# A change to a kernel

A Trainium2 kernel in raw Bass. Each change is traced through the code before it is run; then its result is given, and at the end why.

## The inputs

The reference program's inputs, by name, type and shape:

~~~text
x: float32 [4, 256, 256]
ctx_512: float32 [4, 256, 64]
g_xattn: float32 [1]
g_ffn: float32 [1]
L0_xattn_W: float32 [1, 128]
L0_xattn_b: float32 [1]
L0_ffn_w_router: float32 [256, 32]
L0_ffn_corr_bias: float32 [32]
L0_ffn_gate_w: float32 [32, 256, 176]
L0_ffn_up_w: float32 [32, 256, 176]
L0_ffn_down_w: float32 [32, 176, 256]
L0_ffn_sh_gate_w: float32 [256, 352]
L0_ffn_sh_up_w: float32 [256, 352]
L0_ffn_sh_down_w: float32 [352, 256]
~~~

## The kernel

This version passes the check below. Parts that the changes do not touch are left out, as marked.

~~~python
import math
from contextlib import ExitStack
import concourse.bass as bass
from concourse import mybir
F32 = mybir.dt.float32
BF16 = mybir.dt.bfloat16
I32 = mybir.dt.int32
ALU = mybir.AluOpType
ACT = mybir.ActivationFunctionType
X = mybir.AxisListType.X
P = 128
P_ASEM = 0.6
EPS = 1e-5
TOPK = 6
GROUPS = 8
TOPK_GROUPS = 4
ROUND = 16
XRING = 8
YRING = ROUND
SUMS = 3
ABSENT = -3.0e38
CHOSEN = 3.0e38
BARRED = -1.0e30
def gated_xattn_moe(nc, x, ctx, g_xattn, g_ffn, w_adj, b_adj, w_router, corr_bias, gate_w, up_w, down_w,
                    sh_gate_w, sh_up_w, sh_down_w, out):
    B, N, H = x.shape
    D = ctx.shape[2]
    E, _, M = gate_w.shape
    T = B * N
    J = T // P
    HALVES = N // P
    K = H // P
    I = 2
    MI = M // I
    MS = sh_gate_w.shape[1]
    CHUNKS = [slice(c, min(c + P, MS)) for c in range(0, MS, P)]
    C = len(CHUNKS)
    PER = E // GROUPS
    PAIRS = T * TOPK
    TILES = (PAIRS - E) // P + E
    ROUNDS = -(-TILES // ROUND)
    LEAST = -(-PAIRS // (P * ROUND)) - 1
    ROW = H + E + 1
    PAIR = 2 * T + P
    HOME = PAIR // 4
    GROUP = J // B
    JH = J // 2
    REST = 16 * (J - JH) * TOPK
    BATCH = E // 8
    FETCH = {t: t - XRING + (t > XRING) for t in range(XRING, 2 * ROUND)}
    SEGS = 3
    SOON = E - BATCH
    FLOW = 3
    GUARDS = 8
    AHEAD = 6
    INTO = [s % SUMS for s in range(ROUND - 4)] + [0, 1, 0, 1]
    LEFT = sorted(range(SUMS), key=lambda i: max(s for s in range(ROUND) if INTO[s] == i))
    PLACED = [range(0, GROUP), range(GROUP, JH), range(JH, J)]
    with ExitStack() as stack:
        def sb(name, shape, dt=F32):
            return stack.enter_context(nc.sbuf_tensor(name, shape, dt))
        def bank(name):
            return stack.enter_context(nc.psum_tensor(name, [P, 512], F32))
        def sem(name):
            return stack.enter_context(nc.semaphore(name))
        rows_dram = nc.dram_tensor("rows_dram", [E // 2 * PAIR + P, ROW], F32, kind="Internal").ap()
        sums_dram = [nc.dram_tensor(f"sum{i}_dram", [T + P, H], F32, kind="Internal").ap() for i in range(SUMS)]
        wgu = sb("wgu", [P, E, 2, K, M])
        wd = sb("wd", [MI, E, I, H])
        sgate = sb("sgate", [P, K, MS])
        sup = sb("sup", [P, K, MS])
        sdown = sb("sdown", [P, C, H])
        xs = sb("xs", [P, J, H])
# ... lines 74 to 77 left out
        ctxT = xnT[0:D, 0, :]
        xg_own = sb("xg", [P, XRING - JH, ROW])
        xg = [xg_own[:, i, :] for i in range(XRING - JH)] + [rows[:, j, :] for j in range(JH)]
        ident = sb("ident", [P, P])
        before = sb("before", [P, P], BF16)
        ones = sb("ones", [P, P], BF16)
        region = sb("region", [P, E])
        expert = sb("expert", [P, E])
        iota_i = sb("iota_i", [P, P], I32)
        sign = sb("sign", [P, E])
        part_f = sb("part_f", [P, 1])
        zeros = sb("zeros", [P, ROW])
        dump_f = sb("dump_f", [P, 1])
        half_f = sb("half_f", [P, 1])
        wij = sb("wij", [D, 2])
        wj_wide = sb("wj_wide", [D, P])
        badj = sb("badj", [P, 1])
        gates = sb("gates", [P, 2])
        tg = sb("tg", [P, 2])
        kx = sb("kx", [P, 2])
        cb = sb("cb", [P, E])
        wr = sb("wr", [P, K, E])
        stats = sb("stats", [P, J, 6])
        mv = sb("mv", [P, J, 2])
        rstd = sb("rstd", [P, J])
        rstd2 = sb("rstd2", [P, J])
        power = sb("power", [P, J])
        xa = sb("xa", [P, J])
        xc = sb("xc", [P, J])
        sib = sb("sib", [P, J])
        scores = sb("scores", [P, J, E])
        gkey = sb("gkey", [P, J, GROUPS + 8 - TOPK_GROUPS])
        gmark = sb("gmark", [P, J, GROUPS + 8 - TOPK_GROUPS])
# ... lines 111 to 149 left out
        y = ([xnT[:, k, s * H:(s + 1) * H] for k in range(K) for s in range(T // H)]
             + [w[:, :, :].rearrange("p j e -> p (j e)")[:, 0:H] for w in (scores, chosen, key, mark)]
             + [rows[:, j, 0:H] for j in range(JH, J)])
        ON_ROWS = YRING - (J - JH)
        late = wgu[:, E - BATCH:E, :, :, :].rearrange("p e g k m -> p (e g k m)")
        sh = late[:, 0:2 * C * GROUP * P].rearrange("p (a c t) -> p a c t", a=2, c=C)
        work = late[:, 2 * C * GROUP * P:2 * C * GROUP * P + 4 * H].rearrange("p (a c) -> p a c", a=4)
        ctx_sb = work[:, 0:2, :].rearrange("p a (b d) -> p (a b) d", d=D)
        sig = work
        sfc = comb
        pair = chosen[:, :, :].rearrange("p j e -> p (j e)").rearrange("p (a b) -> p a b", a=4)
        sums = [wgu[:, i * 4:i * 4 + 3, :, :, :].rearrange("p e g k m -> p (e g k m)")[:, 0:J * H].rearrange("p (j c) -> p j c", c=H)
                for i in range(SUMS)]
        pX = [bank(f"pX{i}") for i in range(2)]
        pG = [bank(f"pG{i}") for i in range(2)]
        pH = [bank(f"pH{i}") for i in range(2)]
        pY = [bank(f"pY{i}") for i in range(2)]
        sj_banks = [pG[0], pG[1], pY[0], pY[1]]
        si_banks, warm_bank = pX, pH[1]
        pos_banks = [pH[0][:, 2 * P:4 * P], pH[0], pH[1]]
        count_bank = pH[1][:, 4 * E:6 * E]
        tiles_bank, limit_bank = pH[0][0:2, 0:P], pH[0][:, P:2 * P]
        s_xin = [sem(f"s_xin{b}") for b in range(B)]
        s_ctx, s_wadj, s_gates, s_cb, s_wr, s_shw = (sem(n) for n in
            ("s_ctx", "s_wadj", "s_gates", "s_cb", "s_wr", "s_shw"))
        s_expw = [sem(f"s_expw{i}_{part}") for i in range(8) for part in range(3)]
        s_ready = sem("s_ready")
        s_const, s_clear = sem("s_const"), sem("s_clear")
        s_guard = [sem(f"s_guard{i}") for i in range(GUARDS)]
        s_dve, s_pool, s_table = sem("s_dve"), sem("s_pool"), sem("s_table")
        s_tanh, s_ctxT, s_ctxTc, s_wide, s_sj, s_sib = (sem(n) for n in
            ("s_tanh", "s_ctxT", "s_ctxTc", "s_wide", "s_sj", "s_sib"))
        s_var, s_rstd, s_sig, s_x1 = sem("s_var"), sem("s_rstd"), sem("s_sig"), sem("s_x1")
        s_xn, s_xnT, s_xnTc, s_logit, s_score = (sem(n) for n in ("s_xn", "s_xnT", "s_xnTc", "s_logit", "s_score"))
        s_chosen, s_pos, s_slot, s_tile_of, s_tableT, s_tiles = (sem(n) for n in
            ("s_chosen", "s_pos", "s_slot", "s_tile_of", "s_tableT", "s_tiles"))
        s_scat, s_rest, s_placed = sem("s_scat"), sem("s_rest"), sem("s_placed")
        s_shg, s_shs, s_shh, s_shy, s_shyc = (sem(n) for n in ("s_shg", "s_shs", "s_shh", "s_shy", "s_shyc"))
        s_gu, s_silu, s_h, s_hT, s_hTc, s_y, s_yc = (sem(n) for n in
            ("s_gu", "s_silu", "s_h", "s_hT", "s_hTc", "s_y", "s_yc"))
        s_xT, s_xTc, s_taken = sem("s_xT"), sem("s_xTc"), sem("s_taken")
        s_go, s_passed = sem("s_go"), sem("s_passed")
        s_load = [sem(f"s_load{i}") for i in range(XRING)]
        s_add = [sem(f"s_add{i}") for i in range(YRING)]
        s_sums = [[sem(f"s_sum{i}_{b}") for b in range(B)] for i in range(SUMS)]
        s_fin, s_out = sem("s_fin"), sem("s_out")
        x_rows = x.rearrange("b (h p) c -> p (b h) c", p=P)
        out_rows = out.rearrange("b (h p) c -> p (b h) c", p=P)
        block = stack.enter_context(nc.Block())
        def load_last(eng):
            return eng.value_load(last_i[0:1, 0:1], min_val=LEAST - 1, max_val=ROUNDS - 2) + 1
        def load(eng, t, s, all_placed=False):
            v = eng.value_load(tiles[1:2, bass.ds(t, 1)], min_val=0, max_val=4 * (E // 2 * PAIR - P) + SEGS - 1)
# ... lines 203 to 216 left out
        def _(sp):
            def weights_there(n):
                sp.wait_ge(s_expw[n], 16)
                if n % 3 == 2:
                    sp.sem_inc(s_ready, BATCH)
            sp.dma_start(ctx_sb, ctx.rearrange("b (h p) d -> p (b h) d", p=P)).then_inc(s_ctx, 16)
            for b in range(B):
                sp.dma_start(xs[:, b * HALVES:(b + 1) * HALVES, :],
                             x_rows[:, b * HALVES:(b + 1) * HALVES, :]).then_inc(s_xin[b], 16)
            sp.dma_start(cb[:, :], corr_bias.partition_broadcast(P)).then_inc(s_cb, 16)
            sp.dma_start(wr[:, :, :], w_router.rearrange("(p k) e -> p k e", k=K)).then_inc(s_wr, 16)
            sp.dma_start(sgate[:, :, :], sh_gate_w.rearrange("(p k) m -> p k m", k=K)).then_inc(s_shw, 16)
            sp.dma_start(sup[:, :, :], sh_up_w.rearrange("(p k) m -> p k m", k=K)).then_inc(s_shw, 16)
            for i, c in enumerate(CHUNKS):
                sp.dma_start(sdown[0:c.stop - c.start, i, :], sh_down_w[c, :]).then_inc(s_shw, 16)
            def weights(i, part):
                n = 3 * i + part
                if n >= FLOW:
                    weights_there(n - FLOW)
                es = slice(i * BATCH, (i + 1) * BATCH)
                if part == 0:
                    sp.dma_start(wd[:, es, :, :].rearrange("p e i c -> p e (i c)"),
# ... lines 239 to 248 left out
            sp.wait_ge(s_tiles, 1)
            sp.wait_ge(s_scat, 16 * JH * TOPK)
            for t in range(XRING // 2, XRING):
                load(sp, t, t)
# ... lines 253 to 255 left out
            def guard(i):
                es = slice(i * E // 2 // GUARDS, (i + 1) * E // 2 // GUARDS)
                if i >= 2:
                    sp.wait_ge(s_guard[i - 2], 16)
                sp.dma_start(rows_dram[0:E // 2 * PAIR, :].rearrange("(e q) c -> q e c", q=PAIR)[T:T + P, es, :],
                             zeros[:, :].unsqueeze(1).to_broadcast([P, E // 2 // GUARDS, ROW])).then_inc(s_guard[i], 16)
            sp.wait_ge(s_const, 3)
            for n in range(24 - FLOW, 24):
# ... lines 264 to 271 left out
            with sp.Fori(2, ROUNDS) as i:
                with sp.If(i < last + 1):
                    for s in range(ROUND):
                        load(sp, i * ROUND + s, s, all_placed=True)
            sp.wait_ge(s_gu, last * ROUND + ROUND)
            sp.sem_inc(s_passed, 1)
            for i in LEFT:
# ... lines 279 to 281 left out
                for b in range(B):
                    js = slice(b * HALVES, (b + 1) * HALVES)
                    sp.dma_start(sums[i][:, js, :],
                                 sums_dram[i][0:T, :].rearrange("(j p) c -> p j c", p=P)[:, js, :]).then_inc(s_sums[i][b], 16)
# ... lines 286 to 291 left out
        def _(pool):
            made = [0]
            def chain(ins):
                made[0] += 1
                ins.then_inc(s_pool, 1)
                pool.wait_ge(s_pool, made[0])
            def number(to, pattern, base, channel):
                n = math.prod(size for _, size in pattern)
                chain(pool.iota(iota_i[0:to.shape[0], 0:n], pattern=pattern, base=base, channel_multiplier=channel))
                chain(pool.tensor_copy(to, iota_i[0:to.shape[0], 0:n]))
            chain(pool.memset(ident[:, :], 0.0))
            pool.affine_select(out=ident[:, :], in_=ident[:, :], compare_op=ALU.not_equal, fill=1.0,
                               base=0, pattern=[[-1, P]], channel_multiplier=1).then_inc(s_const, 1)
            pool.memset(power[:, :], -0.5)
            pool.memset(ones[:, :], 1.0)
            chain(pool.memset(before[:, :], 0.0))
            pool.affine_select(out=before[:, :], in_=before[:, :], compare_op=ALU.is_ge, fill=1.0,
                               base=0, pattern=[[-1, P]], channel_multiplier=1).then_inc(s_const, 1)
            number(part_f[:, :], [[0, 1]], 0, 1)
            number(dump_f[:, :], [[0, 1]], T, 1)
            number(region[:, :], [[PAIR, E // 2], [P + 1, 2]], T, 0)
            number(sign[:, :], [[0, E // 2], [2, 2]], -1, 0)
            number(expert[:, :], [[1, E]], 0, 0)
            number(round_at[:, :], [[ROUND, ROUNDS - 2]], 2 * ROUND, 0)
            chain(pool.iota(iota_i[:, :], pattern=[[1, P]], base=0, channel_multiplier=0))
            chain(pool.memset(zeros[:, :], 0.0))
            pool.iota(rows[:, :, H + E:ROW].bitcast(I32).rearrange("p j o -> p (j o)"), pattern=[[P, J]], base=0,
                      channel_multiplier=1).then_inc(s_const, 1)
            for i, g in enumerate((slice(0, GROUP), slice(GROUP, J))):
                pool.wait_ge(s_var, i + 1)
                pool.tensor_tensor(out=rstd[:, g], in0=rstd[:, g], in1=power[:, g], op=ALU.pow).then_inc(s_rstd, 1)
            def second_rstd(b):
                g = slice(b * GROUP, (b + 1) * GROUP)
                pool.wait_ge(s_var, b + 3)
                pool.tensor_tensor(out=rstd2[:, g], in0=rstd2[:, g], in1=power[:, g], op=ALU.pow).then_inc(s_rstd, 1)
            for b in range(2):
                second_rstd(b)
            for i in range(SUMS):
                pool.dma_start(sums_dram[i].rearrange("(j p) c -> p j c", p=P),
                               zeros[:, 0:H].unsqueeze(1).to_broadcast([P, J + 1, H])).then_inc(s_clear, 16)
            def place(j, k):
                done = s_scat if j < JH else s_rest
                pool.indirect_dma_start(rows_dram[:, :], bass.IndirectOffsetOnAxis(ap=row_i[:, j, k:k + 1], axis=0),
                                        rows[:, j, :], None).then_inc(done, 16)
            def add(t, s, i):
                prior = [n for n in range(-ROUND, s) if INTO[n % ROUND] == INTO[s]][-1]
                if isinstance(t, int) and prior < 0:
                    pool.wait_ge(s_clear, 16 * SUMS)
                else:
                    pool.wait_ge(s_add[prior % ROUND], 16 * i + (16 if prior >= 0 else 0))
                pool.wait_ge(s_yc, t + 1)
                pool.sem_inc(s_go, 1)
                pool.indirect_dma_start(sums_dram[INTO[s]][:, :], bass.IndirectOffsetOnAxis(ap=idx[:, s:s + 1], axis=0),
                                        y[s], None, compute_op=ALU.add).then_inc(s_add[s], 16)
            for j in range(JH):
                pool.wait_ge(s_slot, 1 + [j in js for js in PLACED].index(True))
                for k in range(TOPK):
                    place(j, k)
                    if j == 0 and k in (1, 3):
                        second_rstd(2 + k // 2)
            pool.wait_ge(s_slot, 3)
            pool.sem_inc(s_placed, 1)
            for j in range(JH, J):
                for k in range(TOPK):
                    place(j, k)
            pool.wait_ge(s_rest, REST)
            pool.sem_inc(s_placed, 1)
            for t in range(ROUND):
                add(t, t, 0)
            last = load_last(pool)
            with pool.Fori(1, ROUNDS) as i:
                with pool.If(i < last + 1):
                    for s in range(ROUND):
                        add(i * ROUND + s, s, i)
        @block.scalar
        def _(act):
            for c in range(2):
                act.dma_start(wij[:, c:c + 1], w_adj[:, c * D:(c + 1) * D].rearrange("o d -> d o")).then_inc(s_wadj, 16)
            act.dma_start(gates[:, 0:1], g_xattn.partition_broadcast(P)).then_inc(s_gates, 16)
            act.dma_start(gates[:, 1:2], g_ffn.partition_broadcast(P)).then_inc(s_gates, 16)
            act.dma_start(badj[:, :], b_adj.partition_broadcast(P)).then_inc(s_gates, 16)
            act.wait_ge(s_wadj, 32)
            nc.scalar.activation(tg[0:D, :], wij[:, :], ACT.Silu).then_inc(s_table, 1)
            act.wait_ge(s_table, 1)
            for c in range(2):
                act.wait_ge(s_ctxT, c + 1)
                nc.scalar.activation(ctxT[:, c * 512:(c + 1) * 512], pX[c][0:D, :], ACT.Copy).then_inc(s_ctxTc, 1)
            act.wait_ge(s_gates, 48)
            nc.scalar.activation(tg[:, :], gates[:, :], ACT.Tanh).then_inc(s_tanh, 1)
            def sigmoid(j):
                nc.scalar.activation(xs[:, j, :], xs[:, j, :], ACT.Identity, scale=xa[:, j:j + 1],
                                     bias=xc[:, j:j + 1]).then_inc(s_sig, 1)
                if j % HALVES == 0:
                    act.wait_ge(s_sj, j // HALVES + (2 if j < JH else 3))
                if j >= 4:
                    act.wait_ge(s_x1, j - 3)
                nc.scalar.activation(sig[:, j % 4, :], sj_banks[j // HALVES][:, 0:N], ACT.Tanh,
                                     bias=sib[:, j:j + 1], scale=0.5).then_inc(s_sig, 1)
            def copy_xnT(b):
                for j in range(b * GROUP, (b + 1) * GROUP):
                    act.wait_ge(s_xnT, j + 1)
                    nc.scalar.activation(xnT[:, :, j * P:(j + 1) * P],
                                         pX[j % 2][:, 0:K * P].rearrange("p (k t) -> p k t", k=K),
                                         ACT.Copy).then_inc(s_xnTc, 1)
            def score(b):
                act.wait_ge(s_logit, b + 1)
                nc.scalar.activation(scores[:, b * GROUP:(b + 1) * GROUP, :].rearrange("p j e -> p (j e)"),
                                     pH[b % 2][:, 0:GROUP * E], ACT.Tanh, scale=0.5).then_inc(s_score, 1)
            def shared_silu(u):
                b, c = u // C, u % C
                m = CHUNKS[c].stop - CHUNKS[c].start
                act.wait_ge(s_shg, u + 1)
                if b >= 2:
                    act.wait_ge(s_shy, (b - 1) * GROUP)
                nc.scalar.activation(sh[0:m, b % 2, c, :], pG[u % 2][0:m, 0:GROUP * P], ACT.Silu).then_inc(s_shs, 1)
            for j in range(4):
                if j % GROUP == 0:
                    act.wait_ge(s_sib, j // GROUP + 1)
                sigmoid(j)
            copy_xnT(0)
            sigmoid(4)
            score(0)
            sigmoid(5)
            copy_xnT(1)
            shared_silu(0)
            sigmoid(6)
            score(1)
            sigmoid(7)
            for u in (1, 2, 3):
                shared_silu(u)
            copy_xnT(2)
            score(2)
            shared_silu(4)
            copy_xnT(3)
            score(3)
            for u in range(5, 12):
                shared_silu(u)
            def copy_xT(t, par):
                act.wait_ge(s_xT, t + 1)
                nc.scalar.activation(xT[:, par, :, :].rearrange("p k t -> p (k t)"), pX[par][:, 0:K * P],
                                     ACT.Copy).then_inc(s_xTc, 1)
            def silu(t, par):
                act.wait_ge(s_gu, t + 1)
                nc.scalar.activation(sg[:, par, :], pG[par][:, 0:M], ACT.Silu).then_inc(s_silu, 1)
            def scale_y(t, s, reused, i):
                act.wait_ge(s_y, t + 1)
                act.wait_ge(s_taken, t + 1)
                if reused:
                    act.wait_ge(s_add[s], i * 16)
                if s >= ON_ROWS and not reused:
                    act.wait_ge(s_placed, 2)
                nc.scalar.activation(y[s], pY[s % 2][:, 0:H], ACT.Copy, scale=wt[:, s:s + 1]).then_inc(s_yc, 1)
            act.wait_ge(s_tiles, 1)
            act.wait_ge(s_scat, 16 * JH * TOPK)
            for t in range(XRING // 2):
                load(act, t, t)
            copy_xT(0, 0)
            copy_xT(1, 1)
            silu(0, 0)
            def turn(i, s, left=ROUND, old=2, fetch=()):
                t = i * ROUND + s
                if left > 2:
                    copy_xT(t + 2, s % 2)
                if left > 1:
                    silu(t + 1, (s + 1) % 2)
                for n in fetch:
                    load(act, n, n % ROUND)
                if s:
                    scale_y(t - 1, s - 1, old > 0, i)
                elif old:
                    scale_y(t - 1, ROUND - 1, old > 1, i - 1)
            for i in range(2):
                for s in range(ROUND):
                    turn(i, s, left=2 * ROUND, old=i, fetch=[n for n in FETCH if FETCH[n] == i * ROUND + s])
            last = load_last(act)
            with act.Fori(2, ROUNDS - 1) as i:
                with act.If(i < last):
                    for s in range(ROUND):
                        turn(i, s, left=2 * ROUND)
            for s in range(ROUND):
                turn(last, s, ROUND - s)
            scale_y(last * ROUND + (ROUND - 1), ROUND - 1, True, last)
        @block.tensor
        def _(pe):
            def keep_busy(n):
                for _ in range(n):
                    nc.tensor.matmul(warm_bank[:, 0:P], ident[:, :], ident[:, :], start=True, stop=True)
            pe.wait_ge(s_const, 1)
            keep_busy(6)
            pe.wait_ge(s_ctx, 16)
            for j in range(J):
                ins = nc.tensor.transpose(pX[j // 4][0:D, (j % 4) * P:(j % 4 + 1) * P], ctx_sb[:, j, :], ident[:, :])
                if j % 4 == 3:
                    ins.then_inc(s_ctxT, 1)
            pe.wait_ge(s_wadj, 32)
            pe.wait_ge(s_wide, 1)
            for c in range(2):
                pe.wait_ge(s_ctxTc, c + 1)
                for j in range(c * JH, (c + 1) * JH):
                    ins = nc.tensor.matmul(si_banks[c][:, j:j + 1], ctxT[:, j * P:(j + 1) * P], wij[:, 0:1], start=True, stop=True)
                ins.then_inc(s_sj, 1)
                for b in range(c * B // 2, (c + 1) * B // 2):
                    nc.tensor.matmul(sj_banks[b][:, 0:N], wj_wide[:, :],
                                     ctxT[:, b * N:(b + 1) * N], start=True, stop=True).then_inc(s_sj, 1)
            keep_busy(10)
            def router(b):
                js = range(b * GROUP, (b + 1) * GROUP)
                for j in js:
                    pe.wait_ge(s_xn, j + 1)
                    if j >= 2:
                        pe.wait_ge(s_xnTc, j - 1)
                    for k in range(K):
                        ins = nc.tensor.transpose(pX[j % 2][:, k * P:(k + 1) * P], xn[:, j, :].rearrange("t (p k) -> t k p", k=K)[:, k, :], ident[:, :])
                    ins.then_inc(s_xnT, 1)
                if b >= 2:
                    pe.wait_ge(s_score, b - 1)
                for j in js:
                    pe.wait_ge(s_xnTc, j + 1)
                    for k in range(K):
                        ins = nc.tensor.matmul(pH[b % 2][:, (j % GROUP) * E:(j % GROUP + 1) * E],
                                               xnT[:, k, j * P:(j + 1) * P], wr[:, k, :], start=(k == 0), stop=(k == K - 1))
                ins.then_inc(s_logit, 1)
            def places(b):
# ... lines 515 to 518 left out
                place = pos_banks[b][:, 0:many * E]
                nc.tensor.matmul(place, before[:, :], mine.rearrange("p j e -> p (j e)"), start=True, stop=False)
                for j in range(js.start):
                    nc.tensor.matmul(place.rearrange("p (j e) -> p j e", e=E), ones[:, :],
                                     chosen_b[:, j:j + 1, :].to_broadcast([P, many, E]), start=False, stop=False)
                for d in range(1, many):
                    ins = nc.tensor.matmul(pos_banks[b][:, d * E:many * E], ones[:, :],
                                           mine[:, 0:many - d, :].rearrange("p j e -> p (j e)"),
                                           start=False, stop=(d == many - 1))
                if b == 2:
                    for i, blocks in enumerate((JH, J)):
                        for j in range(blocks):
                            ins = nc.tensor.matmul(count_bank[:, i * E:(i + 1) * E], ones[:, :], chosen_b[:, j, :],
                                                   start=(j == 0), stop=(j == blocks - 1))
                ins.then_inc(s_pos, 1)
            def shared_gate_up(u):
                b, c = u // C, CHUNKS[u % C]
                m = c.stop - c.start
                if u < 2:
                    pe.wait_ge(s_sig, 4 * (u + 1))
                else:
                    pe.wait_ge(s_shh, u - 1)
                for i, w in enumerate((sgate, sup)):
                    for k in range(K):
                        ins = nc.tensor.matmul(pG[u % 2][0:m, i * GROUP * P:(i + 1) * GROUP * P], w[:, k, c],
                                               xnT[:, k, b * GROUP * P:(b + 1) * GROUP * P], start=(k == 0), stop=(k == K - 1))
                ins.then_inc(s_shg, 1)
            def shared_down(b):
                pe.wait_ge(s_shh, C * (b + 1))
                for j in range(b * GROUP, (b + 1) * GROUP):
                    if j >= 2:
                        pe.wait_ge(s_shyc, j - 1)
                    for i, c in enumerate(CHUNKS):
                        m = c.stop - c.start
                        ins = nc.tensor.matmul(pY[j % 2][:, 0:H], sh[0:m, b % 2, i, (j % GROUP) * P:(j % GROUP + 1) * P],
                                               sdown[0:m, i, :], start=(i == 0), stop=(i == C - 1))
                    ins.then_inc(s_shy, 1)
# ... lines 556 to 587 left out
            nc.tensor.matmul(limit_bank, limit[:, 0:1].to_broadcast([P, P]), ident[:, :], start=True, stop=False)
            nc.tensor.matmul(limit_bank, lean[:, :], ident[:, :], start=False, stop=True).then_inc(s_tableT, 1)
            shared_down(3)
            pe.wait_ge(s_tiles, 1)
            def transpose_x(s, rounds, par):
                pe.wait_ge(s_load[s], 16 * rounds)
                for k in range(K):
                    ins = nc.tensor.transpose(pX[par][:, k * P:(k + 1) * P], xg[s][:, 0:H].rearrange("t (p k) -> t k p", k=K)[:, k, :], ident[:, :])
                ins.then_inc(s_xT, 1)
            def gate_up(t, par, e):
                pe.wait_ge(s_xTc, t + 1)
                for k in range(K):
                    ins = nc.tensor.matmul(pG[par][:, 0:2 * M].rearrange("t (g m) -> t g m", g=2), xT[:, par, k, :],
                                           wgu[:, bass.ds(e, 1), :, k, :].rearrange("p e g m -> p (e g) m"),
                                           start=(k == 0), stop=(k == K - 1))
                ins.then_inc(s_gu, 1)
            def turn_h(t, par):
                pe.wait_ge(s_h, t + 1)
                for i in range(I):
                    ins = nc.tensor.transpose(pH[par][0:MI, i * P:(i + 1) * P],
                                              h[:, par, :].rearrange("t (p i) -> t i p", i=I)[:, i, :], ident[:, :])
                ins.then_inc(s_hT, 1)
            def down(t, par, e):
                for i in range(I):
                    ins = nc.tensor.matmul(pY[par][:, 0:H], hT[0:MI, par, i, :], wd[:, bass.ds(e, 1), i, :],
                                           start=(i == 0), stop=(i == I - 1))
                ins.then_inc(s_y, 1)
            def look_up(t):
                return pe.value_load(tiles[0:1, bass.ds(t, 1)], min_val=0, max_val=E - 1)
            transpose_x(0, 1, 0)
            transpose_x(1, 1, 1)
# ... lines 619 to 621 left out
            gate_up(0, 0, e_first)
            def iteration(i, first=False, tiles=None):
                e = e_next = None
                for s in range(ROUND):
                    left = tiles - s if tiles else ROUND
# ... lines 627 to 640 left out
                    turn_h(t, s % 2)
                    if e_old is not None:
                        pe.wait_ge(s_hTc, t)
                        down(t - 1, (s + 1) % 2, e_old)
                return e
            iteration(0, first=True)
            pe.wait_ge(s_ready, E)
            last = load_last(pe)
# ... lines 649 to 656 left out
        def _(dve):
            made = [0]
            V = nc.vector
            def link(ins):
                made[0] += 1
                ins.then_inc(s_dve, 1)
                dve.wait_ge(s_dve, made[0])
# ... lines 664 to 667 left out
            dve.wait_ge(s_wadj, 32)
            V.tensor_copy(wj_wide[:, :], wij[:, 1:2].to_broadcast([D, P])).then_inc(s_wide, 1)
            def measure_x(js):
                for j in js:
                    if j % HALVES == 0:
                        dve.wait_ge(s_xin[j // HALVES], 16)
                    ins = V.bn_stats(stats[:, j, :], xs[:, j, :])
                return ins
            def spread_x(js):
                for j in js:
                    ins = V.bn_aggr(mv[:, j, :], stats[:, j, :])
                link(ins)
                V.tensor_scalar(rstd[:, js.start:js.stop], mv[:, js.start:js.stop, 1], EPS, None, ALU.add).then_inc(s_var, 1)
            def line_x(i, js):
                g = slice(js.start, js.stop)
                dve.wait_ge(s_rstd, i + 1)
                link(V.tensor_scalar(xa[:, g], rstd[:, g], kx[:, 0:1], None, ALU.mult))
                link(V.scalar_tensor_tensor(xc[:, g], mv[:, g, 0], -1.0, xa[:, g], op0=ALU.mult, op1=ALU.mult))
                V.tensor_scalar(xc[:, g], xc[:, g], kx[:, 1:2], None, ALU.add)
                link(V.tensor_scalar(xa[:, g], xa[:, g], 1.0, None, ALU.add))
            def bias_of_sig(c):
                dve.wait_ge(s_sj, 1 + c * (1 + B // 2))
                V.tensor_scalar(sib[:, c * JH:(c + 1) * JH], si_banks[c][:, c * JH:(c + 1) * JH], badj[:, 0:1], 0.5,
                                ALU.add, ALU.mult).then_inc(s_sib, 1)
            link(measure_x(range(GROUP)))
            spread_x(range(GROUP))
            ins = measure_x(range(GROUP, 2 * GROUP))
            dve.wait_ge(s_tanh, 1)
            V.tensor_scalar(kx[:, 0:1], tg[:, 0:1], 1.0 - P_ASEM, None, ALU.mult)
            link(V.tensor_scalar(kx[:, 1:2], tg[:, 0:1], P_ASEM / 2, None, ALU.mult))
            line_x(0, range(GROUP))
            dve.wait_ge(s_gates, 48)
            bias_of_sig(0)
            link(measure_x(range(2 * GROUP, J)))
            spread_x(range(GROUP, J))
            def norm_group(b):
                dve.wait_ge(s_rstd, b + 3)
                for j in range(b * GROUP, (b + 1) * GROUP):
                    V.tensor_scalar(xn[:, j, :], xs[:, j, :], mv[:, j, 0:1], rstd2[:, j:j + 1],
                                    ALU.subtract, ALU.mult).then_inc(s_xn, 1)
            def mix_group(b):
                for j in range(b * GROUP, (b + 1) * GROUP):
                    dve.wait_ge(s_sig, 2 * j + 2)
                    V.scalar_tensor_tensor(xs[:, j, :], sig[:, j % 4, :], kx[:, 1:2], xs[:, j, :],
                                           op0=ALU.mult, op1=ALU.add).then_inc(s_x1, 1)
            def measure_group(b):
                js = range(b * GROUP, (b + 1) * GROUP)
                dve.wait_ge(s_x1, js.stop)
                for j in js:
                    ins = V.bn_stats(stats[:, j, :], xs[:, j, :])
                link(ins)
                for j in js:
                    ins = V.bn_aggr(mv[:, j, :], stats[:, j, :])
                link(ins)
                V.tensor_scalar(rstd2[:, js.start:js.stop], mv[:, js.start:js.stop, 1], EPS, None, ALU.add).then_inc(s_var, 1)
            mix_group(0)
            measure_group(0)
            line_x(1, range(GROUP, J))
            bias_of_sig(1)
            mix_group(1)
            norm_group(0)
            measure_group(1)
            norm_group(1)
            dve.wait_ge(s_cb, 16)
            link(V.tensor_scalar(cb[:, :], cb[:, :], 0.5, None, ALU.add))
            dve.wait_ge(s_const, 3)
            def choose(js, marks, keys, n, top):
                for j in js:
                    ins = V.max(best[:, j, :], keys[:, j, 0:n])
                link(ins)
                link(V.memset(best[:, js.start:js.stop, top:8], ABSENT))
                for j in js:
                    ins = V.match_replace(out=marks[:, j, :], in_to_replace=best[:, j, :], in_values=keys[:, j, :],
                                          imm_value=CHOSEN)
                link(ins)
            def choose_groups(b):
                js = PLACED[b]
                many = len(js)
                g = slice(js.start, js.stop)
                dve.wait_ge(s_score, js.stop // GROUP)
                V.scalar_tensor_tensor(sfc[:, g, :], scores[:, g, :], 0.5,
                                       cb[:, :].unsqueeze(1).to_broadcast([P, many, E]), op0=ALU.mult, op1=ALU.add)
                link(V.tensor_scalar(scores[:, g, :], scores[:, g, :], 0.5, 0.5, ALU.mult, ALU.add))
                four = sfc[:, g, :].rearrange("p j (g e) -> p j g e", e=PER)
# ... lines 752 to 763 left out
            def bar_groups(b):
                js = PLACED[b]
                g = slice(js.start, js.stop)
                link(V.tensor_scalar(gmark[:, g, 0:GROUPS], gmark[:, g, 0:GROUPS], CHOSEN, BARRED, ALU.is_lt, ALU.mult))
                for j in js:
                    ins = V.tensor_tensor(key[:, j, 0:E].rearrange("p (g e) -> p g e", e=PER),
                                          sfc[:, j, :].rearrange("p (g e) -> p g e", e=PER),
                                          gmark[:, j, 0:GROUPS].unsqueeze(2).to_broadcast([P, GROUPS, PER]), ALU.add)
                link(ins)
            def choose_experts(b):
                js = PLACED[b]
                g = slice(js.start, js.stop)
                choose(js, mark, key, E, TOPK)
                V.scalar_tensor_tensor(chosen_b[:, g, :], mark[:, g, 0:E], CHOSEN,
                                       sign[:, :].unsqueeze(1).to_broadcast([P, len(js), E]),
                                       op0=ALU.is_equal, op1=ALU.mult).then_inc(s_chosen, 1)
                link(V.tensor_scalar(chosen[:, g, :], mark[:, g, 0:E], CHOSEN, None, ALU.is_equal))
                V.scalar_tensor_tensor(comb[:, g, :], scores[:, g, :], tg[:, 1:2], chosen[:, g, :],
                                       op0=ALU.mult, op1=ALU.mult)
            def choose_rows(b):
                js = PLACED[b]
                many = len(js)
                g = slice(js.start, js.stop)
                dve.wait_ge(s_pos, b + 1)
                link(V.tensor_tensor(mark[:, g, 0:E], pos_banks[b][:, 0:many * E].rearrange("p (j e) -> p j e", e=E),
                                     region[:, :].unsqueeze(1).to_broadcast([P, many, E]), ALU.add))
                link(V.tensor_tensor(mark[:, g, 0:E], mark[:, g, 0:E], chosen[:, g, :], ALU.mult))
                for j in js:
                    ins = V.max(best[:, j, :], mark[:, j, 0:E])
                link(ins)
                V.tensor_scalar(row_i[:, g, :], best[:, g, :], -1.0, None, ALU.add).then_inc(s_slot, 1)
            def shared_gate(u):
                b, c = u // C, u % C
                m = CHUNKS[c].stop - CHUNKS[c].start
                dve.wait_ge(s_shs, u + 1)
                V.tensor_tensor(sh[0:m, b % 2, c, :], sh[0:m, b % 2, c, :], pG[u % 2][0:m, GROUP * P:2 * GROUP * P],
                                ALU.mult).then_inc(s_shh, 1)
            def shared_add(b):
                for j in range(b * GROUP, (b + 1) * GROUP):
                    dve.wait_ge(s_shy, j + 1)
                    V.scalar_tensor_tensor(xs[:, j, :], pY[j % 2][:, 0:H], tg[:, 1:2], xs[:, j, :],
                                           op0=ALU.mult, op1=ALU.add).then_inc(s_shyc, 1)
            choose_groups(0)
# ... lines 807 to 886 left out
            def gate(t, par):
                dve.wait_ge(s_silu, t + 1)
                V.tensor_tensor(h[:, par, :], sg[:, par, :], pG[par][:, M:2 * M], ALU.mult).then_inc(s_h, 1)
            def copy_hT(t, par):
                dve.wait_ge(s_hT, t + 1)
                V.tensor_copy(hT[0:MI, par, :, :].rearrange("p i t -> p (i t)"), pH[par][0:MI, 0:I * P]).then_inc(s_hTc, 1)
            def take(t, s, i, used=True):
                e = dve.value_load(tiles[0:1, bass.ds(t, 1)], min_val=0, max_val=E - 1)
                dve.wait_ge(s_load[s % XRING], 16 * (ROUND // XRING) * i + (16 * (s // XRING) + 16))
                V.tensor_copy(wt[:, s:s + 1], xg[s % XRING][:, bass.ds(e + H, 1)])
                if used:
                    dve.wait_ge(s_add[s], 16 * i)
                V.tensor_scalar(idx[:, s:s + 1], xg[s % XRING][:, H + E:ROW].bitcast(I32), high[:, bass.ds(t, 1)],
                                low[:, bass.ds(t, 1)], ALU.min, ALU.max).then_inc(s_taken, 1)
            take(0, 0, 0, used=False)
            gate(0, 0)
            def turn(i, s, left=ROUND, first=False):
                t = i * ROUND + s
                copy_hT(t, s % 2)
                if left > 1:
                    gate(t + 1, (s + 1) % 2)
                    take(t + 1, (s + 1) % ROUND, i + (s + 1) // ROUND, used=not first or s + 1 >= ROUND)
# ... lines 909 to 931 left out
_INS = ['x', 'ctx_512', 'g_xattn', 'g_ffn', 'L0_xattn_W', 'L0_xattn_b', 'L0_ffn_w_router', 'L0_ffn_corr_bias',
        'L0_ffn_gate_w', 'L0_ffn_up_w', 'L0_ffn_down_w', 'L0_ffn_sh_gate_w', 'L0_ffn_sh_up_w', 'L0_ffn_sh_down_w']
_OUTS = [((4, 256, 256), 'float32')]
def kernel(**inputs):
# ... lines 936 to 941 left out
    for name in _INS:
        a = _np.ascontiguousarray(inputs[name])
        arrays[f"in_{name}_dram"] = a
        args.append(nc.dram_tensor(f"in_{name}_dram", a.shape, _mybir.dt.from_np(a.dtype), kind="ExternalInput").ap())
    for i, (shape, dtype) in enumerate(_OUTS):
        dt = _mybir.dt.from_np(_np.dtype(dtype))
        args.append(nc.dram_tensor(f"out_{i}_dram", shape, dt, kind="ExternalOutput").ap())
# ... lines 949 to 953 left out
~~~

## The check

Each version is built for the chip and then run in the instruction-level simulator with its race detector on. The run must end, and the outputs must be finite and agree with the reference within bounds. A version can fail by a data race, a semaphore race, a deadlock, NaN or inf, wrong values, a read of memory that it has not written, or a refusal by the build. The simulator fills memory that was never written with NaN and refuses most reads of bytes that still belong to an earlier tile.

## Change 1, to the kernel above

~~~diff
--- before.py
+++ after.py
@@ -55,6 +55,7 @@
     AHEAD = 6
     INTO = [s % SUMS for s in range(ROUND - 4)] + [0, 1, 0, 1]
     LEFT = sorted(range(SUMS), key=lambda i: max(s for s in range(ROUND) if INTO[s] == i))
+    SECOND = [3, 5, 6, 7]
     PLACED = [range(0, GROUP), range(GROUP, JH), range(JH, J)]
     with ExitStack() as stack:
         def sb(name, shape, dt=F32):
@@ -92,7 +93,7 @@
         wij = sb("wij", [D, 2])
         wj_wide = sb("wj_wide", [D, P])
         badj = sb("badj", [P, 1])
-        gates = sb("gates", [P, 2])
+        given = sb("given", [1, 3])
         tg = sb("tg", [P, 2])
         kx = sb("kx", [P, 2])
         cb = sb("cb", [P, E])
@@ -168,6 +169,7 @@
         si_banks, warm_bank = pX, pH[1]
         pos_banks = [pH[0][:, 2 * P:4 * P], pH[0], pH[1]]
         count_bank = pH[1][:, 4 * E:6 * E]
+        given_bank = pH[0][:, 0:3]
         tiles_bank, limit_bank = pH[0][0:2, 0:P], pH[0][:, P:2 * P]
         s_xin = [sem(f"s_xin{b}") for b in range(B)]
         s_ctx, s_wadj, s_gates, s_cb, s_wr, s_shw = (sem(n) for n in
@@ -179,6 +181,7 @@
         s_dve, s_pool, s_table = sem("s_dve"), sem("s_pool"), sem("s_table")
         s_tanh, s_ctxT, s_ctxTc, s_wide, s_sj, s_sib = (sem(n) for n in
             ("s_tanh", "s_ctxT", "s_ctxTc", "s_wide", "s_sj", "s_sib"))
+        s_given = sem("s_given")
         s_var, s_rstd, s_sig, s_x1 = sem("s_var"), sem("s_rstd"), sem("s_sig"), sem("s_x1")
         s_xn, s_xnT, s_xnTc, s_logit, s_score = (sem(n) for n in ("s_xn", "s_xnT", "s_xnTc", "s_logit", "s_score"))
         s_chosen, s_pos, s_slot, s_tile_of, s_tableT, s_tiles = (sem(n) for n in
@@ -317,15 +320,18 @@
             chain(pool.memset(zeros[:, :], 0.0))
             pool.iota(rows[:, :, H + E:ROW].bitcast(I32).rearrange("p j o -> p (j o)"), pattern=[[P, J]], base=0,
                       channel_multiplier=1).then_inc(s_const, 1)
-            for i, g in enumerate((slice(0, GROUP), slice(GROUP, J))):
-                pool.wait_ge(s_var, i + 1)
+            def first_rstd(i, g):
+                pool.wait_ge(s_var, i)
                 pool.tensor_tensor(out=rstd[:, g], in0=rstd[:, g], in1=power[:, g], op=ALU.pow).then_inc(s_rstd, 1)
             def second_rstd(b):
                 g = slice(b * GROUP, (b + 1) * GROUP)
-                pool.wait_ge(s_var, b + 3)
+                pool.wait_ge(s_var, SECOND[b])
                 pool.tensor_tensor(out=rstd2[:, g], in0=rstd2[:, g], in1=power[:, g], op=ALU.pow).then_inc(s_rstd, 1)
-            for b in range(2):
-                second_rstd(b)
+            first_rstd(1, slice(0, GROUP))
+            first_rstd(2, slice(GROUP, JH))
+            second_rstd(0)
+            first_rstd(4, slice(JH, J))
+            second_rstd(1)
             for i in range(SUMS):
                 pool.dma_start(sums_dram[i].rearrange("(j p) c -> p j c", p=P),
                                zeros[:, 0:H].unsqueeze(1).to_broadcast([P, J + 1, H])).then_inc(s_clear, 16)
@@ -367,17 +373,17 @@
         def _(act):
             for c in range(2):
                 act.dma_start(wij[:, c:c + 1], w_adj[:, c * D:(c + 1) * D].rearrange("o d -> d o")).then_inc(s_wadj, 16)
-            act.dma_start(gates[:, 0:1], g_xattn.partition_broadcast(P)).then_inc(s_gates, 16)
-            act.dma_start(gates[:, 1:2], g_ffn.partition_broadcast(P)).then_inc(s_gates, 16)
-            act.dma_start(badj[:, :], b_adj.partition_broadcast(P)).then_inc(s_gates, 16)
+            for c, one in enumerate((g_xattn, g_ffn, b_adj)):
+                act.dma_start(given[0:1, c:c + 1], one.unsqueeze(0)).then_inc(s_gates, 16)
             act.wait_ge(s_wadj, 32)
             nc.scalar.activation(tg[0:D, :], wij[:, :], ACT.Silu).then_inc(s_table, 1)
             act.wait_ge(s_table, 1)
             for c in range(2):
                 act.wait_ge(s_ctxT, c + 1)
                 nc.scalar.activation(ctxT[:, c * 512:(c + 1) * 512], pX[c][0:D, :], ACT.Copy).then_inc(s_ctxTc, 1)
-            act.wait_ge(s_gates, 48)
-            nc.scalar.activation(tg[:, :], gates[:, :], ACT.Tanh).then_inc(s_tanh, 1)
+            act.wait_ge(s_given, 1)
+            nc.scalar.activation(tg[:, :], given_bank[:, 0:2], ACT.Tanh).then_inc(s_tanh, 1)
+            nc.scalar.activation(badj[:, :], given_bank[:, 2:3], ACT.Copy).then_inc(s_tanh, 1)
             def sigmoid(j):
                 nc.scalar.activation(xs[:, j, :], xs[:, j, :], ACT.Identity, scale=xa[:, j:j + 1],
                                      bias=xc[:, j:j + 1]).then_inc(s_sig, 1)
@@ -409,8 +415,9 @@
                     act.wait_ge(s_sib, j // GROUP + 1)
                 sigmoid(j)
             copy_xnT(0)
+            score(0)
+            act.wait_ge(s_sib, 4)
             sigmoid(4)
-            score(0)
             sigmoid(5)
             copy_xnT(1)
             shared_silu(0)
@@ -483,6 +490,8 @@
                 ins = nc.tensor.transpose(pX[j // 4][0:D, (j % 4) * P:(j % 4 + 1) * P], ctx_sb[:, j, :], ident[:, :])
                 if j % 4 == 3:
                     ins.then_inc(s_ctxT, 1)
+            pe.wait_ge(s_gates, 48)
+            nc.tensor.matmul(given_bank, ident[0:1, 0:1].to_broadcast([1, P]), given[:, :], start=True, stop=True).then_inc(s_given, 1)
             pe.wait_ge(s_wadj, 32)
             pe.wait_ge(s_wide, 1)
             for c in range(2):
@@ -680,28 +689,28 @@
                 V.tensor_scalar(rstd[:, js.start:js.stop], mv[:, js.start:js.stop, 1], EPS, None, ALU.add).then_inc(s_var, 1)
             def line_x(i, js):
                 g = slice(js.start, js.stop)
-                dve.wait_ge(s_rstd, i + 1)
+                dve.wait_ge(s_rstd, i)
                 link(V.tensor_scalar(xa[:, g], rstd[:, g], kx[:, 0:1], None, ALU.mult))
                 link(V.scalar_tensor_tensor(xc[:, g], mv[:, g, 0], -1.0, xa[:, g], op0=ALU.mult, op1=ALU.mult))
                 V.tensor_scalar(xc[:, g], xc[:, g], kx[:, 1:2], None, ALU.add)
-                link(V.tensor_scalar(xa[:, g], xa[:, g], 1.0, None, ALU.add))
+                return V.tensor_scalar(xa[:, g], xa[:, g], 1.0, None, ALU.add)
             def bias_of_sig(c):
                 dve.wait_ge(s_sj, 1 + c * (1 + B // 2))
                 V.tensor_scalar(sib[:, c * JH:(c + 1) * JH], si_banks[c][:, c * JH:(c + 1) * JH], badj[:, 0:1], 0.5,
                                 ALU.add, ALU.mult).then_inc(s_sib, 1)
-            link(measure_x(range(GROUP)))
-            spread_x(range(GROUP))
-            ins = measure_x(range(GROUP, 2 * GROUP))
+            for js in (range(GROUP), range(GROUP, JH)):
+                link(measure_x(js))
+                spread_x(js)
             dve.wait_ge(s_tanh, 1)
             V.tensor_scalar(kx[:, 0:1], tg[:, 0:1], 1.0 - P_ASEM, None, ALU.mult)
             link(V.tensor_scalar(kx[:, 1:2], tg[:, 0:1], P_ASEM / 2, None, ALU.mult))
-            line_x(0, range(GROUP))
-            dve.wait_ge(s_gates, 48)
+            line_x(1, range(GROUP))
+            dve.wait_ge(s_tanh, 2)
             bias_of_sig(0)
-            link(measure_x(range(2 * GROUP, J)))
-            spread_x(range(GROUP, J))
+            line_x(2, range(GROUP, JH)).then_inc(s_sib, 1)
+            bias_of_sig(1)
             def norm_group(b):
-                dve.wait_ge(s_rstd, b + 3)
+                dve.wait_ge(s_rstd, SECOND[b])
                 for j in range(b * GROUP, (b + 1) * GROUP):
                     V.tensor_scalar(xn[:, j, :], xs[:, j, :], mv[:, j, 0:1], rstd2[:, j:j + 1],
                                     ALU.subtract, ALU.mult).then_inc(s_xn, 1)
@@ -722,11 +731,13 @@
                 V.tensor_scalar(rstd2[:, js.start:js.stop], mv[:, js.start:js.stop, 1], EPS, None, ALU.add).then_inc(s_var, 1)
             mix_group(0)
             measure_group(0)
-            line_x(1, range(GROUP, J))
-            bias_of_sig(1)
+            measure_x(range(JH, JH + GROUP))
+            norm_group(0)
             mix_group(1)
-            norm_group(0)
+            link(measure_x(range(JH + GROUP, J)))
+            spread_x(range(JH, J))
             measure_group(1)
+            line_x(4, range(JH, J)).then_inc(s_sib, 1)
             norm_group(1)
             dve.wait_ge(s_cb, 16)
             link(V.tensor_scalar(cb[:, :], cb[:, :], 0.5, None, ALU.add))
~~~

### Trace

1. The diff in order.
 - `SECOND = [3, 5, 6, 7]` is added.
 - SBUF `gates` [P,2] becomes `given` [1,3].
 - `given_bank = pH[0][:, 0:3]` and semaphore `s_given` are added.
 - Pool: `first_rstd` runs with counts 1, 2, 4, interleaved with `second_rstd(0)` and `(1)`.
 - ACT: three [1,1] DMAs go into `given`; Tanh and Copy read `given_bank`, and `s_tanh` now reaches 2; `score(0)` moves ahead of `sigmoid(4)`, which now waits `s_sib` 4.
 - PE: one matmul goes into `given_bank`.
 - DVE: x statistics are split into 0..1, 2..3 and 4..7; `line_x` ends unlinked; `bias_of_sig(1)` and `norm_group(0)` come earlier.

2. Sizes: T=1024, J=8, GROUP=2, JH=4, HALVES=2, B=4. SBUF grows from 8 to 12 bytes per partition, which is small. One semaphore is added.

3. Who writes `given`? The three DMAs write columns 0, 1 and 2, each with `.then_inc(s_gates, 16)`. PE does `pe.wait_ge(s_gates, 48)`, the full total of all three, so no partial completion can meet it. `one.unsqueeze(0)` on a one-element vector is [1,1], matching `given[0:1, c:c+1]`. The earlier `partition_broadcast(P)` into [P,1] shows the inputs are one-element vectors.

4. Is the new matmul legal? The stationary operand is `ident[0:1, 0:1].to_broadcast([1, P])` (K=1, M=128), the moving operand is [1,3], and the output is [128,3] fp32 in one bank at partition 0. Operands come from SBUF and start at partition 0. Step 0 lies in the free dimension only, so dim 0 still steps one row. `ident[0,0]` is 1.0: the affine_select raises `s_const` to 1, and PE has `pe.wait_ge(s_const, 1)` earlier. The product is given[c] on every partition, with `start=True`, so all 128x3 words that ACT reads are written.

5. Can `given_bank` collide in pH[0]? By the Trainium skill's PSUM page two engines on one bank and quadrant collide, so order is needed. PE writes, then ACT waits `s_given` 1 and reads twice. `keep_busy` writes pH[1]. The next printed user of pH[0] is router(0)'s logits, behind `pe.wait_ge(s_xn, 1)`. `s_xn` comes from norm_group(0), which DVE reaches only after `dve.wait_ge(s_tanh, 2)`, and that count comes from the second ACT read. Ordered.

6. `badj` and `tg`. Tanh writes `tg` and gives `s_tanh` 1; DVE waits 1 before the `kx` lines. Copy writes `badj` and gives 2; DVE waits 2 before bias_of_sig(0) reads `badj[:, 0:1]`. The removed `s_gates` wait on DVE had protected only `badj`. Both increments come from ACT, whose queue the PSUM page calls strict FIFO. `gates` has no remaining printed reader; the left-out lines cannot be checked for one.

7. Does PE's new wait make a cycle? ACT copies ctxT after `s_ctxT` 1 and 2, which PE gives before the new matmul. ACT then waits `s_given`; PE needs only `s_gates` for it, from DMAs issued at ACT's start. No cycle.

8. `s_var` on DVE: spread_x(0..1) gives 1, spread_x(2..3) gives 2, measure_group(0) gives 3, spread_x(4..7) gives 4, measure_group(1) gives 5. Groups 2 and 3 follow with 6 and 7. Their calls are in left-out lines, but their number and order are not altered by the diff.
 Pool waits 1, 2, 3, 4, 5, then `SECOND[2]`=6 and `SECOND[3]`=7 inside the placements. Each wait matches the producer of the columns it reads. `s_rstd` becomes 1, 2, 3, 4, 5, 6, 7. DVE waits 1 in line_x(1), 2 in line_x(2), 3 in norm_group(0), 4 in line_x(4) and 5 in norm_group(1). All agree.

9. Can DVE and Pool block each other? DVE emits 3, then norm_group(0) waits `s_rstd` 3, which Pool gives from `s_var` 3. DVE emits 4 and 5 before waiting 4 in line_x(4) and 5 in norm_group(1). Pool has all it needs. No cycle.

10. `s_sib`: bias_of_sig(0) 1, line_x(2) 2, bias_of_sig(1) 3, line_x(4) 4. ACT waits 1 at j=0, 2 at j=2 and 4 before sigmoid(4).
 Is `xa[:, 0:2]` ready at count 1, when line_x(1) returns an unlinked instruction? The increment is on the bias instruction behind it in the DVE queue, and the two run in queue order. The Vector page says the next op does not start until the pipe empties, but warns that this is not a visibility fence for an immediate reader. That warning concerns an op directly behind the writer. Here ACT waits on the completion of a later DVE instruction that has a queue place of its own. For count 2 the last `xa` write carries the increment, and the `xc` write is one instruction earlier. For count 4 it is the same. This closes on the FIFO queue and the completion increment.

11. Inside `line_x`, does dropping the final link expose a DVE read? After line_x(1) comes bias_of_sig(0), which reads pX, `badj` and writes `sib`. After line_x(2) comes bias_of_sig(1), with the same kind of operands. After line_x(4) comes norm_group(1), reading `xs`, `mv`, `rstd2`. None reads `xa` or `xc`. `kx` is linked before line_x(1).

12. Statistics for 4..7. `measure_x(range(JH, JH + GROUP))` has no link, but norm_group(0) and mix_group(1) do not read `stats[:, 4:6]`. The link on measure_x(6..7) stands behind it, and only then does bn_aggr run. spread_x links `mv` before line_x(4) reads `mv[:, 4:8, 0]`. Does ACT overwrite `xs[:, 4]` before it is measured? sigmoid(4) waits `s_sib` 4, after all four measurements. For j=2 and 3, the measurement is linked before `s_sib` 2. The x loads are covered by `s_xin[2]` at j=4 and `s_xin[3]` at j=6.

13. mix_group(0) waits `s_sig` 2 and 4; mix_group(1) waits 6 and 8. sigmoid(0..3) on ACT need only `s_sib` up to 2 and `s_sj` up to 3, so they finish before copy_xnT(0) blocks. sigmoid(4) also waits `s_x1` 1, already given.

14. bias_of_sig(1) waits `s_sj` 4. PE counts: si half 0 gives 1, sj banks 0 and 1 give 2 and 3, si half 1 gives 4. It reads pX[1] columns 4..7. Router transposes into pX need `s_xn` 1, later on DVE, so no write meets either bias read. sigmoid(4) waits `s_sj` 5, its own bank pY[0].

15. norm_group(0) is earlier than mix_group(1). Does that let PE overwrite something ACT still needs? Router(0) writes pX and pH[0] only. shared_gate_up(0) writes pG[0] after `s_sig` 4 and (1) writes pG[1] after `s_sig` 8, both their own guards. pY is rewritten in shared_down(0) after `s_shh` 3, which needs shared_silu(2), issued after sigmoid(7). The definition of `xn` is left out, so its aliases are not judged.

16. `score(0)` before `sigmoid(4)`: it needs `s_logit` 1, from `s_xn` 2 and copy_xnT(0). DVE reaches norm_group(0) with nothing from sigmoid(4). Then line_x(4) also needs nothing later on ACT, so `s_sib` 4 arrives. copy_xnT(1) needs norm_group(1), likewise free of sigmoid(4). PE's outer order is partly left out; no printed PE wait before router(0) needs `s_sig` above 8.

17. Weighing: the counts of `s_var`, `s_rstd`, `s_sib` and `s_tanh` all match, and no cycle appears. The riskiest new access is the PE write and ACT read of pH[0] ahead of router(0), closed by `dve.wait_ge(s_tanh, 2)` in front of norm_group(0). The remaining doubt is left-out lines using `gates` or an alias of `xn`. The forecast is a pass.

Verdict before the run: it passes the check (chance of passing: 88 in 100).

### Result

The version passed the check. It also gave the right result on a Trainium2 chip.

## Why change 1 passed

A near version failed with a data race:

~~~text
PsumBankConflict: PSUM bank conflict (core 0): DVE READ(pX1) and the earlier PE WRITE(pX1) both use PSUM bank 1, partitions 0-31, and nothing orders them: the earlier instruction is PE instruction #41 and engine DVE is only synchronized with PE instructions through #25.
Prior Instruction I-2644 :  PE Matmult out=[dt.float32@pX1_set+128:[[512, 128], [1, 128]]] in=[dt.float32@ident_set:[[128, 128], [1, 128]], dt.float32@rows_set+290:[[2312, 128], [2, 128]]] start_tensor_calc=True stop_tensor_calc=True is_transpose=True tile_size=(128, 128) tile_position=(0, 0)  update:S[s_xnT]++1
[cut]
~~~

From that version to this one:

~~~diff
--- before.py
+++ after.py
@@ -417,5 +417,5 @@
             copy_xnT(0)
             score(0)
-            act.wait_ge(s_sib, 3)
+            act.wait_ge(s_sib, 4)
             sigmoid(4)
             sigmoid(5)
@@ -709,4 +709,5 @@
             bias_of_sig(0)
             line_x(2, range(GROUP, JH)).then_inc(s_sib, 1)
+            bias_of_sig(1)
             def norm_group(b):
                 dve.wait_ge(s_rstd, SECOND[b])
@@ -737,6 +738,5 @@
             spread_x(range(JH, J))
             measure_group(1)
-            line_x(4, range(JH, J))
-            bias_of_sig(1)
+            line_x(4, range(JH, J)).then_inc(s_sib, 1)
             norm_group(1)
             dve.wait_ge(s_cb, 16)
~~~

The weak place is pX. `si_banks` is pX, so `bias_of_sig(1)` reads pX[1] on DVE, and `router(0)` transposes block 1 into the same bank. PE's waits there are `s_xn`, plus `s_xnTc` from j=2; none names the DVE read.

What orders the pair is DVE's queue. `bias_of_sig(1)` stands directly after `line_x(2, range(GROUP, JH))`, ahead of `norm_group(0)`, whose instructions raise `s_xn`. The PSUM page calls the VectorE queue strict FIFO, so PE cannot pass `pe.wait_ge(s_xn, j + 1)` before the read.

The near version issued `bias_of_sig(1)` after `line_x(4, range(JH, J))`, behind `norm_group(0)`. `s_xn` then released the transposes while the read was still to come. The message names that pair: DVE READ(pX1) against PE #41, I-2644, an `is_transpose=True` write that updates `s_xnT`, with DVE synchronized only through #25. The kernel before the change was protected the same way, with `bias_of_sig(1)` ahead of `norm_group(0)`.

The rule is in the PSUM page and the message: two engines on one bank and quadrant must be ordered, whichever columns they touch. The near version on a chip was not run.

The trace in hindsight. The forecast was right. Step 14 decided it: it placed the `bias_of_sig(1)` read of pX[1] ahead of the `s_xn` that router(0) needs. Step 17 ranked pH[0] as the riskiest access; the near version's failure came from the pX pair. Steps 6, 8, 15 and 16 leaned on left-out lines: later readers of `gates`, the later `second_rstd` producers, the aliases of `xn`, and PE's outer order. The pass and the right chip result settle that none of these breaks this version. I-2644 reads `rows_set`, so the transposed `xn` likely lies in `rows`.

To carry over. When a DVE read of a PSUM bank is moved relative to the instructions whose semaphore lets PE reuse that bank, check that the read still stands ahead of those increments in the DVE queue, even when the columns differ.
